# A change to a kernel

A Trainium2 kernel in raw Bass. Each change is traced through the code before it is run; then its result is given, and at the end why.

## The inputs

The reference program's inputs, by name, type and shape:

~~~text
x: float32 [16, 64, 128, 128]
L0_conv_bias: float32 [1, 64, 1, 1]
L0_conv_up_filter: float32 [12, 12]
L0_conv_dn_filter: float32 [12, 12]
L1_conv_ln1_w: float32 [1, 64, 1, 1]
L1_conv_ln1_b: float32 [1, 64, 1, 1]
L1_conv_pw1_w: float32 [128, 64]
L1_conv_pw1_b: float32 [128]
L1_conv_dw_w: float32 [128, 1, 3, 3]
L1_conv_dw_b: float32 [128]
L1_conv_sca_w: float32 [64, 64]
L1_conv_sca_b: float32 [64]
L1_conv_pw2_w: float32 [64, 64]
L1_conv_pw2_b: float32 [64]
L1_conv_ln2_w: float32 [1, 64, 1, 1]
L1_conv_ln2_b: float32 [1, 64, 1, 1]
L1_conv_pw3_w: float32 [128, 64]
L1_conv_pw3_b: float32 [128]
L1_conv_pw4_w: float32 [64, 64]
L1_conv_pw4_b: float32 [64]
L1_conv_beta1: float32 [1, 64, 1, 1]
L1_conv_beta2: float32 [1, 64, 1, 1]
~~~

## The kernel

This version passes the check below. Parts that the changes do not touch are left out, as marked.

~~~python
from contextlib import ExitStack
import concourse.bass as bass
from concourse import mybir
F32 = mybir.dt.float32
F32R = mybir.dt.float32r
BF16 = mybir.dt.bfloat16
I32 = mybir.dt.int32
ALU = mybir.AluOpType
ACT = mybir.ActivationFunctionType
AX = mybir.AxisListType
P = 128
UP = 2 * P
# ... lines 13 to 19 left out
LN_EPS = 1e-6
def build(nc, x, bias, up_filter, dn_filter, ln1_w, ln1_b, pw1_w, pw1_b, dw_w, dw_b, sca_w, sca_b,
          pw2_w, pw2_b, ln2_w, ln2_b, pw3_w, pw3_b, pw4_w, pw4_b, beta1, beta2, out):
    B, C, H, W = x.shape
    assert (C, H, W) == (64, P, P) and tuple(up_filter.shape) == (TAPS, TAPS)
    IMGS = B * C
    STEPS = IMGS // 2
    HW = H * W
    HALF = HW // 2
    CHUNK_ROWS = 16
    CHUNKS = H // CHUNK_ROWS
    BLOCK_ROWS = 4
    BLOCKS = CHUNK_ROWS // BLOCK_ROWS
    N = BLOCK_ROWS * W
    TAIL = HALF // N
    TILE = P // 2
    UP_N = W + 6
# ... lines 37 to 42 stand in the diff
    l0_half = l0_out.rearrange("n (s r) w -> s n (r w)", s=2)
    out_half = out.rearrange("b c (s r) w -> s (b c) (r w)", s=2)
    with ExitStack() as ctx:
        def sb(name, shape, dt=F32):
            return ctx.enter_context(nc.sbuf_tensor(name, shape, dt))
        def sem(name):
            return ctx.enter_context(nc.semaphore(name))
        bank = [ctx.enter_context(nc.psum_tensor(f"bank{i}", [P, 512], F32)) for i in range(8)]
        stage = sb("stage", [P, 2, 2 * N])
        stage_home = stage[:, :, :].rearrange("p s n -> p (s n)")
        taken = [0]
        def prep_only(pattern, **dims):
# ... lines 55 to 58 left out
            assert taken[0] <= stage_home.shape[-1]
# ... lines 60 to 71 left out
        gate = sb("gate", [P, HALF])
# ... lines 73 to 120 left out
        swap = sb("swap", [P, P])
        diag_of = sb("diag_of", [P, P], I32)
        part_of = sb("part_of", [P, P], I32)
        w_nat = prep_only("p (n a c) -> p n a c", n=5, a=2, c=C)
# ... lines 125 to 139 left out
        w3_part = sb("w3_part", [P, 2, 2, P], F32R)
        w4_part = sb("w4_part", [P, 2, P], F32R)
# ... lines 142 to 148 stand in the diff
        ln1ab = sb("ln1ab", [P, 2])
        ln2ab = sb("ln2ab", [P, 2])
        bias3 = sb("bias3", [P, 2])
        gsum = sb("gsum", [P, CHUNKS * BLOCKS // 2])
# ... lines 153 to 167 left out
        x_biased = sem("x_biased")
# ... lines 169 to 179 left out
        y_stored = [sem(f"y_stored{i}") for i in range(2)]
# ... lines 181 to 185 left out
        g_biased = sem("g_biased")
# ... lines 187 to 189 left out
        g_down_done = sem("g_down_done")
        g_y_ready = sem("g_y_ready")
# ... lines 192 to 204 stand in the diff
        split_done = sem("split_done")
        conv_done = sem("conv_done")
        tgate_ready = sem("tgate_ready")
        gate_done = sem("gate_done")
        bn1_done = sem("bn1_done")
# ... lines 210 to 215 stand in the diff
        std_ready = sem("std_ready")
        ln1_ready = sem("ln1_ready")
        ln2_ready = sem("ln2_ready")
        gtot_ready = sem("gtot_ready")
        sca_done = sem("sca_done")
        attn_ready = sem("attn_ready")
# ... lines 222 to 241 left out
        block = ctx.enter_context(nc.Block())
        def tap_bank(t):
# ... lines 244 to 257 stand in the diff
        def each_unit(eng, unit, lag):
            for u in range(4):
                unit(u, u % 2, True, u >= 1)
            with eng.Fori(2, UNITS // 2) as i:
                for k in range(2):
                    unit(i * 2 + k, k, True, True)
            if lag:
                unit(UNITS, 0, False, True)
        def by_rank(eng, separable, general):
            eng.wait_ge(rank_known, 1)
            flag = eng.value_load(is_rank1[0:1, 0:1], min_val=0, max_val=1)
            with eng.If(flag > 0):
                separable()
            with eng.Else():
                general()
        def each_batch(eng, batch):
            batch(0, True, False, B > 1)
            if B > 2:
                batch(1, True, True, True)
            if B > 3:
                with eng.Fori(0, B - 3) as i:
                    batch(i + 2, True, True, True)
            if B > 1:
                batch(B - 1, True, True, False)
            batch(B, False, True, False)
        SLOTS = CHUNKS * BLOCKS
# ... lines 284 to 296 stand in the diff
                sp.dma_start(filt[:, f, :, :].rearrange("p a b -> p (a b)"),
                             src.rearrange("a b -> (a b)").partition_broadcast(P)).then_inc(filt_landed, 16)
            sp.dma_start(bias_bc[:, 0, :],
                         bias.rearrange("a c h w -> (a c h w)").partition_broadcast(P)).then_inc(filt_landed, 16)
            def load(u, slot, wait):
                if wait:
                    sp.wait_ge(x_biased, u - 1)
                sp.dma_start(raw[:, slot, :, :], x_rows[:, bass.ds(u * 4, 4), :]).then_inc(x_landed[slot], 16)
            def store(u, slot):
                sp.wait_ge(y_ready, u * 2 + 2)
                sp.dma_start(l0_rows[:, bass.ds(u * 4, 4), :], y[:, slot, :, :]).then_inc(y_stored[slot], 16)
            def load_chunk(b, c, slot, wait=True):
                q = b * CHUNKS + c
                if wait:
                    sp.wait_ge(split_done, (q - 1) * len(PIECES))
                    sp.wait_ge(pair_top, q - 1)
                    sp.wait_ge(pair_bottom, q - 1)
                    sp.wait_ge(col_lower, q - 1)
                    sp.wait_ge(col_upper, q - 1)
                    sp.sem_inc(sp_waited, 1)
                lo = 1 if c == 0 else 0
                n = CHUNK_ROWS + 2 - lo - (1 if c == CHUNKS - 1 else 0)
                row = 0 if c == 0 else c * CHUNK_ROWS - 1
# ... lines 320 to 345 stand in the diff
                    sp.wait_ge(y_stored[slot], 16 * (UNITS // 2))
            def general():
                def unit(u, slot, now, before):
                    if now:
                        if not (isinstance(u, int) and u < 2):
                            sp.wait_ge(g_biased, u - 1)
                        sp.dma_start(raw2[:, slot, :, :], x_rows[:, bass.ds(u * 4, 4), :]
                                     ).then_inc(g_landed[slot], 16)
                    if before:
                        sp.wait_ge(g_y_ready, u)
                        sp.dma_start(l0_rows[:, bass.ds(u * 4 - 4, 4), :], y2[:, 1 - slot, :, :]
                                     ).then_inc(g_stored[1 - slot], 16)
# ... lines 358 to 373 stand in the diff
                    sp.sem_inc(sp_waited, 1)
                for s in range(2):
                    sp.dma_start(res[64 * s:64 * s + 64, q * 4 * N:(q + 1) * 4 * N],
                                 l0_half[s, bass.ds(b * C, C), q * 4 * N:(q + 1) * 4 * N]
                                 ).then_inc(res_landed[q], 16)
            def store_out(b, q):
                slot = q % 2
                sp.wait_ge(outb_ready, b * TAIL + q * 2 + 2)
                sp.sem_inc(sp_waited, 1)
                for s in range(2):
                    sp.dma_start(out_half[s, bass.ds(b * C, C), q * 2 * N:(q + 1) * 2 * N],
# ... lines 385 to 393 stand in the diff
                def residuals(*parts):
                    for q in parts if conv else ():
                        load_res(b, q)
                for c in range(CHUNKS):
                    if conv and c + 2 < CHUNKS:
# ... lines 399 to 418 stand in the diff
                        residuals(1)
                    if c == 7:
                        stores(5, 6)
                        residuals(2)
                stores(7)
                residuals(3)
            each_batch(sp, batch)
            for slot in range(2):
                sp.wait_ge(out_stored[slot], 32 * B * (TAIL // 4))
        @block.gpsimd
        def _(pool):
            for lo, n, base, step, per_row in ((0, UP, PAD_LO + 1, -1, 2), (UP, P, PAD_LO, -2, 1),
                                               (UP + P, P, P + PAD_LO, -2, 1)):
                pool.iota(tap_of[:, lo:lo + n], [[step, n]], base=base,
# ... lines 433 to 444 left out
            def prep(ins):
                made[0] += 1
                ins.then_inc(pool_prep, 1)
# ... lines 448 to 457 left out
            pool.sem_inc(taps_ready, 1)
# ... lines 459 to 471 left out
            pool.sem_inc(corr_ready, 1)
# ... lines 473 to 487 left out
            if B > 1:
                pool.wait_ge(bias_spread, B - 1)
            bias_flat = bias_bc[:, :, :].rearrange("p b c -> p (b c)")
            def separable():
                def unit(u, slot, now, before):
# ... lines 493 to 495 left out
                    pool.tensor_tensor(biased[:, slot, :, :], raw[:, slot, :, :],
                                       bias_flat[:, bass.ds(u * 4, 4)].unsqueeze(2).to_broadcast([P, 4, W]),
                                       ALU.add).then_inc(x_biased, 1)
                each_unit(pool, unit, False)
            def general():
# ... lines 501 to 503 left out
                def unit(u, slot, now, before):
# ... lines 505 to 507 left out
                    pool.tensor_tensor(x_pad[:, slot, :, 3:3 + W], raw2[:, slot, :, :],
                                       bias_flat[:, bass.ds(u * 4, 4)].unsqueeze(2).to_broadcast([P, 4, W]),
                                       ALU.add).then_inc(g_biased, 1)
# ... lines 511 to 515 left out
            pool.memset(paired[C:P, :, CHUNK_ROWS + 1, :].bitcast(F32), 0.0).then_inc(pads_zeroed, 1)
            pool.wait_ge(pads_zeroed, 3)
            def split_lo(b, c, piece):
                slot, q = c % 2, b * CHUNKS + c
                lo, hi = PIECES[piece]
                if c == 0:
                    lo = max(lo, 1)
                if c == CHUNKS - 1:
                    hi = min(hi, CHUNK_ROWS + 1)
                if piece == 0:
                    pool.wait_ge(split_hi, q + 1)
                pool.tensor_tensor(split[C:P, slot, lo:hi, 1:W + 1], rawc[C:P, slot, lo:hi, :],
                                   split[C:P, slot, lo:hi, 1:W + 1], ALU.subtract).then_inc(split_done, 1)
                pool.wait_ge(split_done, q * len(PIECES) + piece + 1)
            def tail_lo(source, hi_ready, n, slot, done):
                pool.wait_ge(hi_ready, n + 1)
                pool.tensor_tensor(part[:, slot, 1, :], source, part[:, slot, 0, :],
                                   ALU.subtract).then_inc(done, 1)
                pool.wait_ge(done, n + 1)
# ... lines 535 to 556 left out
        def _(pe):
# ... lines 558 to 577 left out
            def step(g, u, k, live):
                top, bottom = (k - 1) % 2, k % 2
                if live[0]:
                    if k % 2 == 0:
                        pe.wait_ge(x_biased, u + 1)
# ... lines 583 to 622 left out
                if live[3]:
                    h, par = g - 3, (k - 3) % 2
                    pe.wait_ge(z_ready, h * 2 + 2)
                    if not (isinstance(h, int) and h < 1):
# ... lines 627 to 640 left out
                             ident[:, :], start=True, stop=True)
            for n, dst in ((2, bank[7][:, 3 * P:3 * P + C]), (3, bank[7][:, 3 * P + C:4 * P]), (4, bank[4][:, 0:C])):
# ... lines 643 to 652 stand in the diff
                def unit(u, slot, now, before):
                    if now:
                        pe.wait_ge(g_biased, u + 1)
                        for q in range(2):
                            for h in range(2):
                                acc = bank[2 * q + h]
                                if not (isinstance(u, int) and u < 1):
# ... lines 660 to 667 left out
                    if before:
                        pe.wait_ge(g_z_ready, u * 4)
                        if not (isinstance(u, int) and u < 2):
                            pe.wait_ge(g_y_ready, u - 1)
                        n = 0
                        for t in range(PAIRS):
                            q = (t + 1) % 2
                            at = 3 + (t - 5 - q) // 2
                            for h in range(2):
                                mm = nc.tensor.matmul(bank[4][:, :], band2[:, t, UP + h * P:UP + (h + 1) * P],
                                                      z_pad[:, 1 - slot, q, h, :, at:at + W],
                                                      start=(n == 0), stop=(n == 2 * PAIRS - 1))
# ... lines 680 to 685 stand in the diff
                slot, q, n = c % 2, b * CHUNKS + c, b * SLOTS + i
                if j == 0:
# ... lines 688 to 692 left out
                if not (isinstance(b, int) and b == 0 and i < 3):
                    pe.wait_ge(gate_done, n - (1, 1, 4)[i] if i < 3 else n - 2)
                acc = bank[i % 3]
                def window(tile, t):
                    lo = BLOCK_ROWS * j + t // 3
                    return tile[:, slot, lo:lo + BLOCK_ROWS, t % 3:t % 3 + W]
# ... lines 699 to 711 left out
                if i == SLOTS - 1:
                    nc.tensor.matmul(acc[:, N - W:N], corr_part[:, :], edge_bottom[:, :],
# ... lines 714 to 718 left out
            def swap_stats(n):
# ... lines 720 to 726 stand in the diff
                nc.tensor.matmul(acc[:, :], w[:, 1, :], data[:, 0, :], start=True, stop=False)
                nc.tensor.matmul(acc[:, :], w[:, 0, :], data[:, 0, :], start=False, stop=False)
                return nc.tensor.matmul(acc[:, :], w[:, 0, :], data[:, 1, :], start=False, stop=True)
            def pw2_block(b, j):
                if j >= 2:
                    pe.wait_ge(x2_ready, b * TAIL + j - 1)
                elif not (isinstance(b, int) and b == 0):
# ... lines 734 to 736 left out
            def ffn_block(b, j):
# ... lines 738 to 743 left out
                if j < TAIL:
                    pe.wait_ge(x2_parts, n + 1)
                    if not (isinstance(b, int) and b == 0 and j < 1):
                        pe.wait_ge(tgate2_ready, n)
                    three_terms(bank[5], w3_part[:, :, 1, :], part[:, j % 2, :, :]).then_inc(u2_done, 1)
                    if not (isinstance(b, int) and b == 0 and j < 1):
                        pe.wait_ge(gate2_ready, n)
                    three_terms(bank[6], w3_part[:, :, 0, :], part[:, j % 2, :, :]).then_inc(u1_done, 1)
# ... lines 752 to 766 stand in the diff
                        pe.wait_ge(gtot_ready, b)
                        nc.tensor.matmul(bank[7][:, 4:5], wsca[:, :], gtot[:, :], start=True,
                                         stop=True).then_inc(sca_done, 1)
                    if tail and PW2_AT <= i < LN2_AT:
                        if i == PW2_AT:
                            pe.wait_ge(w2_ready, 3 * b)
                        for j in range(2):
                            pw2_block(b - 1, 2 * (i - PW2_AT) + j)
                    if tail and FFN_AT <= i < FFN_AT + TAIL + 2:
                        if i == FFN_AT:
                            pe.wait_ge(w3_ready, 3 * b)
                        ffn_block(b - 1, i - FFN_AT)
            each_batch(pe, batch)
        @block.scalar
        def _(act):
# ... lines 782 to 784 left out
            for n, (src, rows) in enumerate(((pw1_w, P), (pw3_w, P), (pw2_w, C), (pw4_w, C), (sca_w, C))):
                for s in range(2):
                    act.dma_start(w_nat[0:rows, n, s, :], src[:, :]).then_inc(const_landed, 16)
            def col_load(n, src, lo=0):
                for s in range(2):
                    act.dma_start(col[64 * s:64 * s + 64, n:n + 1], src[lo:lo + C, :]).then_inc(vector_landed, 16)
            vec4 = "a c h w -> c (a h w)"
            col_load(LN1W, ln1_w.rearrange(vec4))
            col_load(LN1B, ln1_b.rearrange(vec4))
# ... lines 794 to 805 left out
            def step(g, u, k, live):
                def scale_up(c):
                    h, par = g - 2, k % 2
                    act.wait_ge(s2_done, h * 2 + 1 + c)
                    if c == 0 and not (isinstance(h, int) and h < 2):
                        act.wait_ge(s3_done, h - 1)
                    nc.scalar.activation(z[:, par, c, :, :].rearrange("p m u -> p (m u)"),
                                         bank[(1, 5)[par] + c][:, :], ACT.Copy, scale=SLOPE).then_inc(z_scaled, 1)
                if live[2]:
                    for c in range(2):
                        scale_up(c)
                if live[0]:
                    act.wait_ge(s1_done, g + 1)
                    if not (isinstance(g, int) and g < 2):
                        act.wait_ge(s2_done, g * 2 - 2)
                    nc.scalar.activation(s1[:, k % 2, :, :].rearrange("p m u -> p (m u)"), bank[0][:, :],
                                         ACT.Copy).then_inc(s1_out, 1)
# ... lines 823 to 836 left out
            def norm_chunk(b, c):
                slot = c % 2
                lo, hi = (1 if c == 0 else 0), CHUNK_ROWS + (1 if c == CHUNKS - 1 else 2)
                act.wait_ge(chunk_landed[slot], b * (16 * CHUNKS) + (c - slot) * 16 + 32)
                flat = rawc[:, slot, lo:hi, :].rearrange("p r w -> p (r w)")
                nc.scalar.activation(flat, flat, ACT.Identity, bias=ln1ab[:, 1:2],
                                     scale=ln1ab[:, 0:1]).then_inc(chunk_normed, 1)
            def pair_chunk(b, c):
                slot, q = c % 2, b * CHUNKS + c
                lo, hi = (1 if c == 0 else 0), CHUNK_ROWS + (1 if c == CHUNKS - 1 else 2)
                act.wait_ge(chunk_normed, q + 1)
# ... lines 848 to 856 left out
            def gate_block(b, i):
# ... lines 858 to 861 left out
                nc.scalar.activation(t_gate[:, i % 2, :], bank[i % 3][C:P, :], ACT.Identity,
                                     bias=col_o[C:P, 2:3]).then_inc(tgate_ready, 1)
            def sqrt_var(n):
                act.wait_ge(var_ready, n + 1)
                nc.scalar.activation(lnt[:, 4:5], lnt[:, 3:4], ACT.Sqrt).then_inc(std_ready, 1)
# ... lines 867 to 871 left out
            def x2_hi(b, j):
# ... lines 873 to 875 left out
                nc.scalar.activation(part[:, j % 2, 0, :], res[:, j * N:(j + 1) * N],
                                     ACT.Copy).then_inc(x2_hi_ready, 1)
            def ffn_block(b, j):
# ... lines 879 to 885 left out
                if j < TAIL:
                    act.wait_ge(u2_done, n + 1)
                    if not (isinstance(b, int) and b == 0 and j < 2):
# ... lines 889 to 891 left out
                if j >= 3:
                    o = j - 3
# ... lines 894 to 900 stand in the diff
            pair_chunk(0, 0)
            col_chunk(0, 0)
            norm_chunk(0, 1)
            def batch(b, conv, tail, nxt):
                for i in range(SLOTS):
                    if tail and i == 0:
                        act.wait_ge(gate_done, b * SLOTS)
# ... lines 908 to 916 left out
                    if conv and i < SPLIT_AT or nxt and i >= SPLIT_AT:
# ... lines 918 to 921 left out
                    if nxt and i == LN1_AT + 2:
                        act.wait_ge(ln1_ready, b + 2)
# ... lines 924 to 926 left out
                    if tail and PW2_AT <= i < PW2_AT + TAIL // 2 - 2:
                        for j in range(2):
                            gate_hi(b - 1, 2 * (i - PW2_AT) + 4 + j)
                    if tail and i == 0:
                        act.wait_ge(sca_done, b)
# ... lines 932 to 945 stand in the diff
        @block.vector
        def _(dve):
            made = [0]
            def prep(ins):
                made[0] += 1
                ins.then_inc(dve_prep, 1)
# ... lines 952 to 954 left out
            for f in range(2):
                c0 = filt[:, f, CENTRE, CENTRE:CENTRE + 1]
                prep(nc.vector.reciprocal(recip[:, f:f + 1], c0))
                prep(nc.vector.tensor_scalar(ratio[:, f, :, :], filt[:, f, :, :], recip[:, f:f + 1], None, ALU.mult))
                prep(nc.vector.tensor_tensor(
                    resid[:, f, :, :], ratio[:, f, :, CENTRE:CENTRE + 1].to_broadcast([P, TAPS, TAPS]),
                    ratio[:, f, CENTRE:CENTRE + 1, :].to_broadcast([P, TAPS, TAPS]), ALU.mult))
# ... lines 962 to 979 left out
            dve.sem_inc(rank_known, 1)
            dve.wait_ge(tap_index, 13)
            for a in range(2):
                for lo, hi, f in ((0, UP, 0), (UP, BAND, 1)):
                    for t in range(PAIRS):
                        ins = nc.vector.tensor_scalar(masked[:, t, lo:hi], tap_of[:, lo:hi], float(t),
# ... lines 986 to 989 left out
            dve.sem_inc(bands_ready, 1)
# ... lines 991 to 996 left out
            def weights_out(n):
# ... lines 998 to 1016 left out
                if n == 5:
# ... lines 1018 to 1032 left out
                    dve.sem_inc(consts_ready, 1)
            def step(g, u, k, live):
                def leaky_up(c):
                    h, par = g - 2, k % 2
                    dve.wait_ge(z_scaled, h * 2 + 1 + c)
                    zc = z[:, par, c, :, :].rearrange("p m u -> p (m u)")
                    nc.vector.tensor_tensor(zc, zc, bank[(1, 5)[par] + c][:, :], ALU.max).then_inc(z_ready, 1)
                if live[2]:
                    for c in range(2):
                        leaky_up(c)
                if live[4]:
                    h, kk = g - 4, k % 4
                    slot, pos = kk // 2, 2 * (kk % 2)
                    dve.wait_ge(s4_done, h + 1)
                    if kk % 2 == 0 and not (isinstance(h, int) and h < 4):
                        dve.wait_ge(y_stored[slot], (h - kk) * 4)
                    nc.vector.tensor_copy(y[:, slot, pos:pos + 2, :].rearrange("p m w -> p (m w)"),
                                          bank[4][:, 0:2 * W]).then_inc(y_ready, 1)
                if live[3]:
                    h, par = g - 3, (k - 3) % 2
                    dve.wait_ge(s3_done, h + 1)
                    if not (isinstance(h, int) and h < 2):
                        dve.wait_ge(s4_done, h - 1)
                    nc.vector.tensor_copy(s3[:, par, :, :, :].rearrange("p k m h -> p (k m h)"),
                                          bank[3][:, :]).then_inc(s3_out, 1)
            def general():
                made2 = [0]
                def link(ins):
                    made2[0] += 1
                    ins.then_inc(g_chain, 1)
                    dve.wait_ge(g_chain, made2[0])
# ... lines 1064 to 1071 left out
                for f in range(2):
                    for s in range(PAIRS):
                        for t in range(PAIRS):
                            ins = nc.vector.tensor_scalar(masked2[:, t, :], tap_of[:, f * UP:(f + 1) * UP],
                                                          float(t), pairs2[:, f, t, s:s + 1],
                                                          ALU.is_equal, ALU.mult)
                        link(ins)
                        link(nc.vector.tensor_reduce(band2[:, s, f * UP:(f + 1) * UP],
                                                     masked2[:, :, :].rearrange("p t o -> p o t"), AX.X, ALU.add))
                dve.sem_inc(g_bands, 1)
                def unit(u, slot, now, before):
# ... lines 1083 to 1089 left out
                    if before:
                        dve.wait_ge(g_down_done, u)
                        if not (isinstance(u, int) and u < 3):
                            dve.wait_ge(g_stored[1 - slot], (u + slot) * 8 - 16)
# ... lines 1094 to 1126 stand in the diff
                    dve.wait_ge(ln_chain, n * CHAIN + count[0])
                dve.wait_ge(mv_ready, n + 1)
                dve.wait_ge(mv_swapped, n + 1)
                link(nc.vector.tensor_tensor(lnt[:, 0:2], mv[:, :], bank[7][:, 0:2], ALU.add))
                link(nc.vector.tensor_tensor(lnt[:, 2:3], mv[:, 0:1], bank[7][:, 0:1], ALU.subtract))
                link(nc.vector.tensor_scalar(lnt[:, 2:3], lnt[:, 2:3], lnt[:, 2:3], 0.25, ALU.mult, ALU.mult))
                link(nc.vector.tensor_scalar(lnt[:, 1:2], lnt[:, 1:2], 0.5, LN_EPS, ALU.mult, ALU.add))
                nc.vector.tensor_tensor(lnt[:, 3:4], lnt[:, 1:2], lnt[:, 2:3], ALU.add).then_inc(var_ready, 1)
                dve.wait_ge(std_ready, n + 1)
                link(nc.vector.reciprocal(lnt[:, 5:6], lnt[:, 4:5]))
                link(nc.vector.tensor_tensor(ab[:, 0:1], lnt[:, 5:6], col[:, w:w + 1], ALU.mult))
# ... lines 1138 to 1150 stand in the diff
                if not (isinstance(b, int) and b == 0 and c < 2):
                    dve.wait_ge(conv_done, (q - 1) * BLOCKS)
                if c == 0:
                    nc.vector.memset(split[:, slot, 0, :].bitcast(F32), 0.0)
                    nc.vector.memset(paired[0:C, slot, 0, :].bitcast(F32), 0.0)
                if c == CHUNKS - 1:
                    nc.vector.memset(split[:, slot, CHUNK_ROWS + 1, :].bitcast(F32), 0.0)
                    nc.vector.memset(paired[0:C, slot, CHUNK_ROWS + 1, :].bitcast(F32), 0.0)
                    nc.vector.memset(paired[C:P, slot, CHUNK_ROWS, :].bitcast(F32), 0.0)
                    nc.vector.memset(col_pair[:, slot, CHUNK_ROWS - 1, :].bitcast(F32), 0.0)
                dve.wait_ge(chunk_normed, q + 1)
                nc.vector.tensor_copy(split[:, slot, lo:hi, 1:W + 1], rawc[:, slot, lo:hi, :]).then_inc(split_hi, 1)
            def pair_chunk(b, c):
                slot, q = c % 2, b * CHUNKS + c
                hi = CHUNK_ROWS + (1 if c == CHUNKS - 1 else 2)
                nc.vector.tensor_copy(paired[C:P, slot, 0:hi - 1, 1:W + 1],
                                      rawc[C:P, slot, 1:hi, :]).then_inc(pair_bottom, 1)
                rows = CHUNK_ROWS - (1 if c == CHUNKS - 1 else 0)
                nc.vector.tensor_copy(col_pair[C:P, slot, 0:rows, :],
                                      rawc[C:P, slot, 2:2 + rows, :]).then_inc(col_upper, 1)
# ... lines 1171 to 1181 left out
            def pw2_pair(b, j0):
                for j in (j0, j0 + 1):
# ... lines 1184 to 1188 left out
                    nc.vector.scalar_tensor_tensor(out=xb, in0=bank[3 + j % 2][:, :],
                                                   scalar=col[:, BETA1:BETA1 + 1], in1=xb,
                                                   op0=ALU.mult, op1=ALU.add).then_inc(x2_ready, 1)
                for j in (j0, j0 + 1):
                    dve.wait_ge(x2_ready, b * TAIL + j + 1)
                    nc.vector.bn_stats(stats2[:, j, :], res[:, j * N:(j + 1) * N]).then_inc(bn2_done, 1)
            def gate_ffn(b, j):
# ... lines 1196 to 1198 left out
                if not (isinstance(b, int) and b == 0 and j < 2):
                    dve.wait_ge(gate2_parts, n - 1)
                nc.vector.scalar_tensor_tensor(out=gate2[:, j % 2, :], in0=bank[6][:, :],
                                               scalar=bias3[:, 0:1], in1=t_gate2[:, j % 2, :],
                                               op0=ALU.add, op1=ALU.mult).then_inc(gate2_ready, 1)
            def gate_ffn_lo(b, j):
                dve.wait_ge(gate2_hi_ready, b * TAIL + j + 1)
                nc.vector.tensor_tensor(part[:, 2 + j % 2, 1, :], gate2[:, j % 2, :],
                                        part[:, 2 + j % 2, 0, :], ALU.subtract).then_inc(gate2_parts, 1)
            def add_ffn(b, o):
                slot = o // 2 % 2
                dve.wait_ge(pw4_done, b * TAIL + o + 1)
                if o % 2 == 0 and not (isinstance(b, int) and b == 0 and o < 4):
                    dve.wait_ge(out_stored[slot], b * (8 * TAIL) + o // 4 * 32)
                nc.vector.scalar_tensor_tensor(out=t_out[:, slot, o % 2, :], in0=bank[3 + o % 2][:, :],
# ... lines 1214 to 1222 stand in the diff
            def batch(b, conv, tail, nxt):
                for i in range(SLOTS):
# ... lines 1225 to 1227 left out
                    if conv and i < SPLIT_AT or nxt and i >= SPLIT_AT:
# ... lines 1229 to 1232 left out
                    if tail and i == 0:
                        dve.wait_ge(attn_ready, b)
                        nc.vector.tensor_scalar(wbd2_b[:, :], wbd2[:, :], attn[:, :], None,
                                                ALU.mult).then_inc(w2_ready, 1)
                        dve.wait_ge(w2_ready, 3 * b - 2)
                        nc.vector.tensor_copy(w2_part[:, 0, :], wbd2_b[:, :]).then_inc(w2_ready, 1)
                        dve.wait_ge(w2_ready, 3 * b - 1)
                        nc.vector.tensor_tensor(w2_part[:, 1, :], wbd2_b[:, :], w2_part[:, 0, :],
# ... lines 1241 to 1255 stand in the diff
                        dve.wait_ge(b3_done, b)
                        nc.vector.tensor_tensor(bias3[:, :], bank[7][:, 8:10], col[:, PW3B1:PW3B2 + 1],
                                                ALU.add).then_inc(w3_ready, 1)
# ... lines 1259 to 1261 left out
                        nc.vector.tensor_tensor(w3_part[:, 1, :, :], wbd3_b[:, :, :], w3_part[:, 0, :, :],
                                                ALU.subtract).then_inc(w3_ready, 1)
                    if tail and 0 <= i - FFN_AT - 2 < TAIL:
                        add_ffn(b - 1, i - FFN_AT - 2)
# ... lines 1266 to 1275 stand in the diff
            each_batch(dve, batch)
NAMES = ["x", "L0_conv_bias", "L0_conv_up_filter", "L0_conv_dn_filter", "L1_conv_ln1_w", "L1_conv_ln1_b",
# ... lines 1278 to 1295 left out
~~~

## The check

Each version is built for the chip and then run in the instruction-level simulator with its race detector on. The run must end, and the outputs must be finite and agree with the reference within bounds. A version can fail by a data race, a semaphore race, a deadlock, NaN or inf, wrong values, a read of memory that it has not written, or a refusal by the build. The simulator fills memory that was never written with NaN and refuses most reads of bytes that still belong to an earlier tile.

## Change 1, to the kernel above

~~~diff
--- before.py
+++ after.py
@@ -37,6 +37,10 @@
     UP_AT = (0, UP - UP_N)
     DOWN_N = W // 2 + 4
     DOWN_AT = (0, W - DOWN_N)
+    UNITS_PER = C // 4
+    EARLY = B - 2
+    STAGES = 4
+    assert UNITS_PER == TAIL and B > 3
     l0_out = nc.dram_tensor("l0_out", [IMGS, H, W], F32, kind="Internal").ap()
     x_rows = x.rearrange("b c h w -> h (b c) w")
     l0_rows = l0_out.rearrange("n h w -> h n w")
@@ -142,7 +146,11 @@
         col = sb("col", [P, 16])
         LN1W, LN1B, SCAB, PW2B, LN2W, LN2B, PW3B1, PW3B2, PW4B, BETA1, BETA2, OUTB = range(12)
         col_o = sb("col_o", [P, 4])
-        stats1 = sb("stats1", [P, TAIL, 6])
+        stats1 = gate[:, 0:EARLY * TAIL * 6].rearrange("p (v k) -> p v k", k=6)
+        late1 = sb("late1", [P, (B - EARLY) * TAIL, 6])
+        mv1 = sb("mv1", [P, B, 2])
+        ln1t = sb("ln1t", [P, 8, B])
+        ln1_all = sb("ln1_all", [P, B, 2])
         stats2 = sb("stats2", [P, TAIL, 6])
         mv = sb("mv", [P, 2])
         lnt = sb("lnt", [P, 8])
@@ -192,13 +200,12 @@
         g_stored = [sem(f"g_stored{i}") for i in range(2)]
         pe_prep = sem("pe_prep")
         res_landed = [sem(f"res_landed{i}") for i in range(4)]
-        stage_landed = [sem(f"stage_landed{i}") for i in range(2)]
+        stage_landed = [sem(f"stage_landed{i}") for i in range(STAGES)]
         pads_zeroed = sem("pads_zeroed")
         pair_top = sem("pair_top")
         pair_bottom = sem("pair_bottom")
         col_lower = sem("col_lower")
         col_upper = sem("col_upper")
-        first_landed = sem("first_landed")
         chunk_landed = [sem(f"chunk_landed{i}") for i in range(2)]
         chunk_normed = sem("chunk_normed")
         split_hi = sem("split_hi")
@@ -210,6 +217,11 @@
         ln_chain = sem("ln_chain")
         stats_made = sem("stats_made")
         sp_waited = sem("sp_waited")
+        mv1_ready = sem("mv1_ready")
+        mv1_swapped = sem("mv1_swapped")
+        var1_ready = sem("var1_ready")
+        std1_ready = sem("std1_ready")
+        ln1_chain = sem("ln1_chain")
         mv_ready = sem("mv_ready")
         mv_swapped = sem("mv_swapped")
         var_ready = sem("var_ready")
@@ -244,14 +256,24 @@
             return bank[5 + t // 4][:, t % 4 * P:t % 4 * P + P]
         def tap_staged(t):
             return t_gate2[:, t // 4, t % 4 * P:t % 4 * P + P] if t < 8 else tap_bank(t)
-        def each_step(eng, step, lags):
+        LATE = 2 * UNITS_PER
+        def stage_slot(v):
+            return stage[:, v // 2, v % 2 * N:(v % 2 + 1) * N]
+        def each_step(eng, step, lags, beside=None):
             def live(g):
                 return [0 <= g - lag < STEPS for lag in range(lags)]
             for g in range(8):
                 step(g, g // 2, g % 4, live(g))
-            with eng.Fori(2, STEPS // 4) as i:
+            plain = LATE // 2 if beside else STEPS // 4
+            with eng.Fori(2, plain) as i:
                 for k in range(4):
                     step(i * 4 + k, i * 2 + k // 2, k, [True] * lags)
+            if beside:
+                with eng.Fori(LATE // STAGES, UNITS // STAGES) as i:
+                    for k in range(2 * STAGES):
+                        step(i * 8 + k, i * 4 + k // 2, k % 4, [True] * lags)
+                        if k % 2 == 1:
+                            beside(i - LATE // STAGES, k // 2)
             for g in range(STEPS, STEPS + lags - 1):
                 step(g, g // 2, g % 4, live(g))
         UNITS = IMGS // 4
@@ -284,13 +306,10 @@
         PW2_AT = 2
         LN2_AT = PW2_AT + TAIL // 2
         FFN_AT = LN2_AT + 3
-        BN1_AT = LN2_AT - 1
-        LN1_AT = BN1_AT + TAIL
+        LN1_AT = LN2_AT - 1 + TAIL
         SPLIT_AT = SLOTS - BLOCKS
         PIECES = ((0, 6), (6, 12), (12, CHUNK_ROWS + 2))
         PIECE_AT = ((0,), (1,), (2,), ())
-        def ln2_index(b):
-            return 2 * b if not (isinstance(b, int) and b == B) else 2 * B - 1
         @block.sync
         def _(sp):
             for f, src in enumerate((up_filter, dn_filter)):
@@ -320,26 +339,38 @@
                 for s in range(2):
                     sp.dma_start(rawc[64 * s:64 * s + 64, slot, lo:lo + n, :],
                                  l0_out[bass.ds(b * C, C), row:row + n, :]).then_inc(chunk_landed[slot], 16)
-            def load_first(biased_count, early):
-                if early:
-                    for slot in range(2):
-                        sp.wait_ge(y_stored[slot], 16 * (C // 8))
+            def load_stage(b, j):
+                v, slot = b * TAIL + j, j % STAGES
+                sp.wait_ge(bn1_done, v + 1)
+                sp.sem_inc(sp_waited, 1)
                 for s in range(2):
-                    sp.dma_start(gate[64 * s:64 * s + 64, :], l0_half[s, 0:C, :]).then_inc(first_landed, 16)
-                load_chunk(0, 0, 0, False)
-                sp.wait_ge(biased_count, UNITS)
-                load_chunk(0, 1, 1, False)
+                    sp.dma_start(stage_slot(slot)[64 * s:64 * s + 64, :],
+                                 l0_half[s, bass.ds(b * C, C), j * N:(j + 1) * N]).then_inc(stage_landed[slot], 16)
             def separable():
                 AHEAD = 4
                 for u in range(AHEAD + 2):
                     load(u, u % 2, u >= 2)
                     if u >= AHEAD:
                         store(u - AHEAD, u % 2)
-                with sp.Fori(3, UNITS // 2) as i:
+                with sp.Fori(3, LATE // 2) as i:
                     for k in range(2):
                         load(i * 2 + k, k, True)
                         store(i * 2 + k - AHEAD, k)
-                load_first(x_biased, True)
+                for slot in range(2):
+                    sp.wait_ge(y_stored[slot], 8 * UNITS_PER)
+                load_chunk(0, 0, 0, False)
+                with sp.Fori(0, EARLY) as b:
+                    for j in range(UNITS_PER):
+                        u = b * UNITS_PER + (j + LATE)
+                        load(u, j % 2, True)
+                        store(u - AHEAD, j % 2)
+                        if j == 0:
+                            for slot in range(2):
+                                sp.wait_ge(y_stored[slot], b * (8 * UNITS_PER) + 8 * UNITS_PER)
+                            sp.sem_inc(sp_waited, 1)
+                        load_stage(b, j)
+                sp.wait_ge(x_biased, UNITS)
+                load_chunk(0, 1, 1, False)
                 for u in range(UNITS - AHEAD, UNITS):
                     store(u, u % 2)
                 for slot in range(2):
@@ -358,16 +389,13 @@
                 each_unit(sp, unit, True)
                 for slot in range(2):
                     sp.wait_ge(g_stored[slot], 16 * (UNITS // 2))
-                load_first(g_biased, False)
+                load_chunk(0, 0, 0, False)
+                sp.wait_ge(g_biased, UNITS)
+                load_chunk(0, 1, 1, False)
+                with sp.Fori(0, EARLY) as b:
+                    for j in range(TAIL):
+                        load_stage(b, j)
             by_rank(sp, separable, general)
-            def load_stage(b, q):
-                slot = q % 2
-                sp.wait_ge(bn1_done, b * TAIL + q * 2 - 2)
-                sp.sem_inc(sp_waited, 1)
-                for s in range(2):
-                    sp.dma_start(stage[64 * s:64 * s + 64, slot, :],
-                                 l0_half[s, bass.ds(b * C, C), q * 2 * N:(q + 1) * 2 * N]
-                                 ).then_inc(stage_landed[slot], 16)
             def load_res(b, q):
                 if not (isinstance(b, int) and b == 0):
                     sp.wait_ge(sum_ready, b * TAIL - TAIL + q * 4 + 4)
@@ -385,9 +413,6 @@
                                  t_out[64 * s:64 * s + 64, slot, :, :].rearrange("p a n -> p (a n)")
                                  ).then_inc(out_stored[slot], 16)
             def batch(b, conv, tail, nxt):
-                def stages(*parts):
-                    for q in parts if nxt else ():
-                        load_stage(b + 1, q)
                 def stores(*parts):
                     for q in parts if tail else ():
                         store_out(b - 1, q)
@@ -399,20 +424,13 @@
                         load_chunk(b, c + 2, c % 2)
                     elif nxt and c + 2 >= CHUNKS:
                         load_chunk(b + 1, c + 2 - CHUNKS, c % 2)
-                    if c == 1:
-                        stages(0, 1)
-                    if c == 2:
-                        stages(2)
-                    if c == 3:
-                        stages(3, 4)
+                    if isinstance(b, int) and b == 0:
+                        for j in range(4):
+                            load_stage(EARLY + c // 4, c % 4 * 4 + j)
                     if c == 4:
-                        stages(5)
                         stores(0)
-                        stages(6)
                     if c == 5:
-                        stores(1)
-                        stages(7)
-                        stores(2)
+                        stores(1, 2)
                         residuals(0)
                     if c == 6:
                         stores(3, 4)
@@ -643,10 +661,19 @@
                 mm = nc.tensor.matmul(dst, w_nat[0:C, n, :, :].rearrange("p a c -> p (a c)"),
                                       ident[0:C, 0:C], start=True, stop=True)
             mm.then_inc(pe_prep, 1)
+            def swap_first(n, lo, hi):
+                pe.wait_ge(mv1_ready, n + 1)
+                nc.tensor.matmul(bank[7][:, 16:16 + 2 * (hi - lo)], swap[:, :],
+                                 mv1[:, lo:hi, :].rearrange("p b s -> p (b s)"), start=True,
+                                 stop=True).then_inc(mv1_swapped, 1)
+            def step_and_swap(g, u, k, live):
+                step(g, u, k, live)
+                if isinstance(g, int) and g == STEPS + 1:
+                    swap_first(0, 0, EARLY)
             def separable():
                 pe.wait_ge(bands_ready, 1)
                 pe.wait_ge(taps_staged, 2)
-                each_step(pe, step, 5)
+                each_step(pe, step_and_swap, 5)
             def general():
                 pe.wait_ge(g_bands, 1)
                 pe.wait_ge(g_zeroed, 2)
@@ -680,6 +707,7 @@
                                 n += 1
                         mm.then_inc(g_down_done, 1)
                 each_unit(pe, unit, True)
+                swap_first(0, 0, EARLY)
             by_rank(pe, separable, general)
             def conv_block(b, i):
                 c, j = i // BLOCKS, i % BLOCKS
@@ -720,7 +748,6 @@
                 pe.wait_ge(mv_ready, n + 1)
                 nc.tensor.matmul(bank[7][:, 0:2], swap[:, :], mv[:, :], start=True,
                                  stop=True).then_inc(mv_swapped, 1)
-            swap_stats(0)
             pe.wait_ge(consts_ready, 1)
             pe.wait_ge(pads_zeroed, 3)
             def three_terms(acc, w, data):
@@ -752,15 +779,15 @@
             def batch(b, conv, tail, nxt):
                 for i in range(SLOTS):
                     if tail and i == LN2_AT + 2:
-                        swap_stats(ln2_index(b))
+                        swap_stats(b - 1)
                     if tail and i == FFN_AT:
                         pe.wait_ge(ln2_ready, b)
                         for o in range(2):
                             mm = nc.tensor.matmul(bank[7][:, 8 + o:9 + o], wbd3[:, o, :], ln2ab[:, 1:2],
                                                   start=True, stop=True)
                         mm.then_inc(b3_done, 1)
-                    if nxt and i == LN1_AT + 2:
-                        swap_stats(b * 2 + 1)
+                    if isinstance(b, int) and b == 1 and i == 1:
+                        swap_first(1, EARLY, B)
                     if conv:
                         conv_block(b, i)
                     if tail and i == 0:
@@ -894,7 +921,10 @@
                     act.wait_ge(sum_ready, n - 2)
                     nc.scalar.activation(t_out[:, o // 2 % 2, o % 2, :], t_out[:, o // 2 % 2, o % 2, :],
                                          ACT.Identity, bias=col[:, OUTB:OUTB + 1]).then_inc(outb_ready, 1)
-            sqrt_var(0)
+            def sqrt_first(n, lo, hi):
+                act.wait_ge(var1_ready, n + 1)
+                nc.scalar.activation(ln1t[:, 4, lo:hi], ln1t[:, 3, lo:hi], ACT.Sqrt).then_inc(std1_ready, 1)
+            sqrt_first(0, 0, EARLY)
             act.wait_ge(ln1_ready, 1)
             norm_chunk(0, 0)
             act.wait_ge(pads_zeroed, 3)
@@ -932,14 +962,14 @@
                         nc.scalar.activation(attn[:, :], bank[7][:, 4:5], ACT.Sigmoid,
                                              bias=col[:, SCAB:SCAB + 1]).then_inc(attn_ready, 1)
                     if tail and i == LN2_AT + 1:
-                        sqrt_var(ln2_index(b))
+                        sqrt_var(b - 1)
                     if tail and FFN_AT <= i < FFN_AT + TAIL + 3:
                         ffn_block(b - 1, i - FFN_AT)
                     c = i // BLOCKS + 2
                     if conv and i % BLOCKS == 2 and c < CHUNKS:
                         norm_chunk(b, c)
-                    if nxt and i == LN1_AT + 1:
-                        sqrt_var(b * 2 + 1)
+                    if isinstance(b, int) and b == 1 and i == 1:
+                        sqrt_first(1, EARLY, B)
                     if nxt and i == SPLIT_AT + 2:
                         norm_chunk(b + 1, 1)
             each_batch(act, batch)
@@ -1094,33 +1124,73 @@
                         nc.vector.tensor_copy(y2[:, 1 - slot, :, :].rearrange("p m w -> p (m w)"),
                                               bank[4][:, :]).then_inc(g_y_ready, 1)
                 each_unit(dve, unit, True)
-            def bn_first(j):
-                if j == 0:
-                    dve.wait_ge(first_landed, 32)
-                nc.vector.bn_stats(stats1[:, j, :], gate[:, j * N:(j + 1) * N]).then_inc(bn1_done, 1)
+            dve.sem_inc(bn1_done, STAGES)
+            def bn1(group, slot):
+                dve.wait_ge(stage_landed[slot], group * 32 + 32)
+                nc.vector.bn_stats(stats1[:, bass.ds(group * STAGES + slot, 1), :].rearrange("p a b -> p (a b)"),
+                                   stage_slot(slot)).then_inc(bn1_done, 1)
+            def bn1_late(n):
+                v = EARLY * TAIL + n
+                dve.wait_ge(stage_landed[v % STAGES], v // STAGES * 32 + 32)
+                nc.vector.bn_stats(late1[:, n, :], stage_slot(v % STAGES)).then_inc(bn1_done, 1)
+            def gather_first(stats, lo, hi):
+                dve.wait_ge(bn1_done, STAGES + hi * TAIL)
+                for b in range(lo, hi):
+                    ins = nc.vector.bn_aggr(mv1[:, b, :], stats[:, (b - lo) * TAIL:(b - lo + 1) * TAIL, :].rearrange(
+                        "p a b -> p (a b)"))
+                ins.then_inc(mv1_ready, 1)
+            def coefs_first(n, lo, hi):
+                done = [8 * n]
+                def link(ins):
+                    done[0] += 1
+                    ins.then_inc(ln1_chain, 1)
+                    dve.wait_ge(ln1_chain, done[0])
+                def term(k):
+                    return ln1t[:, k, lo:hi]
+                def mean_or_var(k):
+                    return bank[7][:, 16:16 + 2 * (hi - lo)].rearrange("p (b s) -> p b s", s=2)[:, :, k]
+                dve.wait_ge(mv1_ready, n + 1)
+                dve.wait_ge(mv1_swapped, n + 1)
+                nc.vector.tensor_tensor(term(0), mv1[:, lo:hi, 0], mean_or_var(0), ALU.add)
+                nc.vector.tensor_tensor(term(1), mv1[:, lo:hi, 1], mean_or_var(1), ALU.add)
+                link(nc.vector.tensor_tensor(term(2), mv1[:, lo:hi, 0], mean_or_var(0), ALU.subtract))
+                link(nc.vector.scalar_tensor_tensor(out=term(2), in0=term(2), scalar=0.25, in1=term(2),
+                                                    op0=ALU.mult, op1=ALU.mult))
+                link(nc.vector.tensor_scalar(term(1), term(1), 0.5, LN_EPS, ALU.mult, ALU.add))
+                nc.vector.tensor_tensor(term(3), term(1), term(2), ALU.add).then_inc(var1_ready, 1)
+                dve.wait_ge(std1_ready, n + 1)
+                link(nc.vector.reciprocal(term(5), term(4)))
+                link(nc.vector.tensor_scalar(ln1_all[:, lo:hi, 0], term(5), col[:, LN1W:LN1W + 1], None, ALU.mult))
+                link(nc.vector.scalar_tensor_tensor(out=term(6), in0=term(0), scalar=-0.5, in1=ln1_all[:, lo:hi, 0],
+                                                    op0=ALU.mult, op1=ALU.mult))
+                link(nc.vector.tensor_scalar(ln1_all[:, lo:hi, 1], term(6), col[:, LN1B:LN1B + 1], None, ALU.add))
+            def use_first(b):
+                nc.vector.tensor_copy(ln1ab[:, :], ln1_all[:, bass.ds(b, 1), :].rearrange("p a b -> p (a b)")
+                                      ).then_inc(ln1_ready, 1)
             def separable():
                 def step_and_stats(g, u, k, live):
                     step(g, u, k, live)
                     if isinstance(g, int) and 2 <= g < 2 + OUT_PARTS:
                         weights_out(g - 2)
-                    if isinstance(g, int) and g >= STEPS:
-                        for j in range(6 * (g - STEPS), min(6 * (g - STEPS) + 6, TAIL)):
-                            bn_first(j)
-                each_step(dve, step_and_stats, 5)
+                    if isinstance(g, int) and g == STEPS:
+                        gather_first(stats1, 0, EARLY)
+                each_step(dve, step_and_stats, 5, bn1)
             def general_and_stats():
                 made[0] = before_paths
                 for n in range(OUT_PARTS):
                     weights_out(n)
                 general()
-                for j in range(TAIL):
-                    bn_first(j)
+                with dve.Fori(0, EARLY * TAIL // STAGES) as i:
+                    for slot in range(STAGES):
+                        bn1(i, slot)
+                gather_first(stats1, 0, EARLY)
             by_rank(dve, separable, general_and_stats)
             CHAIN = 9
-            def halves_stats(n, stats):
+            def halves_stats():
                 dve.sem_inc(stats_made, 1)
-                nc.vector.bn_aggr(mv[:, :], stats[:, :, :].rearrange("p a b -> p (a b)")).then_inc(mv_ready, 1)
-            def norm_coefs(n, w, b_, ab, ready):
-                count = [0]
+                nc.vector.bn_aggr(mv[:, :], stats2[:, :, :].rearrange("p a b -> p (a b)")).then_inc(mv_ready, 1)
+            def norm_coefs(n):
+                count, w, b_, ab = [0], LN2W, LN2B, ln2ab
                 def link(ins):
                     count[0] += 1
                     ins.then_inc(ln_chain, 1)
@@ -1138,13 +1208,7 @@
                 link(nc.vector.tensor_scalar(lnt[:, 6:7], lnt[:, 0:1], -0.5, None, ALU.mult))
                 link(nc.vector.tensor_tensor(lnt[:, 6:7], lnt[:, 6:7], ab[:, 0:1], ALU.mult))
                 link(nc.vector.tensor_tensor(ab[:, 1:2], lnt[:, 6:7], col[:, b_:b_ + 1], ALU.add))
-                dve.sem_inc(ready, 1)
-            def bn1(b, j):
-                slot = j // 2 % 2
-                if j % 2 == 0:
-                    dve.wait_ge(stage_landed[slot], (b - 1) * (8 * TAIL) + (j // 4 + 1) * 32)
-                nc.vector.bn_stats(stats1[:, j, :], stage[:, slot, j % 2 * N:(j % 2 + 1) * N]
-                                   ).then_inc(bn1_done, 1)
+                dve.sem_inc(ln2_ready, 1)
             def split_chunk(b, c):
                 slot, q = c % 2, b * CHUNKS + c
                 lo, hi = (1 if c == 0 else 0), CHUNK_ROWS + (1 if c == CHUNKS - 1 else 2)
@@ -1214,9 +1278,8 @@
                                                scalar=col[:, BETA2:BETA2 + 1],
                                                in1=res[:, o * N:(o + 1) * N],
                                                op0=ALU.mult, op1=ALU.add).then_inc(sum_ready, 1)
-            dve.wait_ge(bn1_done, TAIL)
-            halves_stats(0, stats1)
-            norm_coefs(0, LN1W, LN1B, ln1ab, ln1_ready)
+            coefs_first(0, 0, EARLY)
+            use_first(0)
             dve.wait_ge(pads_zeroed, 3)
             split_chunk(0, 0)
             pair_chunk(0, 0)
@@ -1241,15 +1304,19 @@
                                                 ALU.subtract).then_inc(w2_ready, 1)
                     if conv:
                         gate_block(b, i, tail)
-                    if nxt and BN1_AT <= i < BN1_AT + TAIL:
-                        bn1(b + 1, i - BN1_AT)
+                    if isinstance(b, int) and b == 0:
+                        bn1_late(i)
+                    if isinstance(b, int) and b == 0 and i == SLOTS - 1:
+                        gather_first(late1, EARLY, B)
+                    if isinstance(b, int) and b == 1 and i == 1:
+                        coefs_first(1, EARLY, B)
                     if tail and PW2_AT <= i < LN2_AT:
                         pw2_pair(b - 1, 2 * (i - PW2_AT))
                     if tail and i == LN2_AT:
                         dve.wait_ge(bn2_done, b * TAIL)
-                        halves_stats(ln2_index(b), stats2)
+                        halves_stats()
                     if tail and i == LN2_AT + 1:
-                        norm_coefs(ln2_index(b), LN2W, LN2B, ln2ab, ln2_ready)
+                        norm_coefs(b - 1)
                     if tail and i == LN2_AT + 2:
                         for o in range(2):
                             nc.vector.tensor_scalar(wbd3_b[:, o, :], wbd3[:, o, :], ln2ab[:, 0:1], None, ALU.mult)
@@ -1266,10 +1333,8 @@
                     if tail and not conv and 0 <= i - FFN_AT - 1 < TAIL:
                         gate_ffn_lo(b - 1, i - FFN_AT - 1)
                     if nxt and i == LN1_AT:
-                        dve.wait_ge(bn1_done, (b + 2) * TAIL)
-                        halves_stats(b * 2 + 1, stats1)
-                    if nxt and i == LN1_AT + 1:
-                        norm_coefs(b * 2 + 1, LN1W, LN1B, ln1ab, ln1_ready)
+                        dve.wait_ge(chunk_normed, (b + 1) * CHUNKS)
+                        use_first(b + 1)
                 if conv:
                     dve.wait_ge(gate_done, (b + 1) * SLOTS)
                     nc.vector.tensor_reduce(gtot[:, :], gsum[:, :], AX.X, ALU.add).then_inc(gtot_ready, 1)
~~~

### Trace

1. The hunks, in order.
   - Constants: adds `EARLY = B - 2`, `STAGES = 4`, `UNITS_PER`.
   - Buffers: `stats1` becomes a view of `gate`. New are `late1`, `mv1`, `ln1t`, `ln1_all`.
   - Semaphores: four `stage_landed`. `first_landed` goes. `mv1_ready`, `mv1_swapped`, `var1_ready`, `std1_ready`, `ln1_chain` are new.
   - `each_step` gets a `beside` loop, and `BN1_AT` and `ln2_index` go.
   - SP: `load_first` goes. `load_stage` runs beside the units, in the general path and in batch 0.
   - PE: `swap_first` writes `bank[7][:, 16:...]`. `swap_stats` is renumbered.
   - ACT: `sqrt_first`.
   - DVE: `bn1`, `bn1_late`, `gather_first`, `coefs_first`, `use_first`. LN2 coefficients keep `CHAIN = 9`, and the batch body is rearranged.

2. Loop ranges. C = 64 gives `UNITS_PER` 16, and HALF/N = 8192/512 gives TAIL 16. LATE = 32 units.
   - The plain loop `Fori(2, 16)` covers steps 8..63. The `beside` loop runs i = 8..4B-1, steps 64..32B-1.
   - `beside(i - 8, k // 2)` gives groups 0..4B-9, so 16(B-2) statistics, equal to `EARLY * TAIL`. The ranges agree.

3. Are the stage slots reused safely? DVE gives `sem_inc(bn1_done, STAGES)`, and SP waits `bn1_done >= v + 1`.
   - v = 0..3 pass on the credit.
   - v = 4 needs 5, the credit plus statistic 0, which is the reader of slot 0.
   - Later, v needs statistic v-4. The two DMAs give 32 per slot, and DVE waits `group * 32 + 32`. Only one pair per slot is in flight, so partial increments cannot fill the count. Closed.

4. Does a stage read of `l0_out` come before its stores? At j = 0 of b, SP has issued stores through unit 16b+28 and waits `y_stored[slot] >= 128b + 128`, eight stores per slot per batch. DVE refills a `y` slot only after `dve.wait_ge(y_stored[slot], (h - kk) * 4)`, so each slot has one store in flight. The rows of batch b have landed.

5. Can DVE and SP block each other in that phase? After step g = 2u+1, DVE has produced y through h = 2u-3, then waits for stage v = u-32. SP issues that after `store(u - 4)`, which needs h = 2u-7. `load(u)` needs `x_biased >= u-1`, which depends only on earlier units. The stage needs statistic v-4. No cycle follows.

6. Who used `stage` and `gate` before? `prep_only` places setup data in `stage`. The first stage load follows `y_stored >= 128`, which DVE reaches after steps past 8, behind the last `weights_out` at step 7. What else shares `gate` or `rawc` is in left-out lines, so nothing is concluded there.

7. The first statistics handover. `gather_first(stats1, 0, EARLY)` at DVE step STEPS waits `4 + 16*EARLY`, all of the credit and statistics, and gives `mv1_ready` 1. PE swaps after its step STEPS+1. DVE's step STEPS needs only PE work of step STEPS or earlier, so neither holds the other.

8. Late statistics. `bn1_late(i)` for i = 0..31 uses v = 16(B-2)+i. SP issues four loads per chunk over eight chunks, 32 in all. `gather_first(late1, EARLY, B)` waits 4+16B after i = 31, and 16B statistics plus 4 exist. `late1` holds 32 rows. Closed.

9. PE at b = 1. At i = 0 the SCA matmul writes `bank[7][:, 4:5]` and ACT reads it for the sigmoid. At i = 1 `swap_first(1, EARLY, B)` waits only `mv1_ready >= 2`, given in batch 0, and writes `bank[7][:, 16:20]`. Does any wait put ACT's read first? The printed wait that implies `attn_ready` is `w2_ready` at i = 2, one block later. By the Trainium skill (PSUM) two engines in one bank and quadrant at once collide even on disjoint columns. This stays a possible conflict, depending on timing and on whether ACT is late.

10. The new chain counter: does the base of `coefs_first` agree with its number of links? The code is `done = [8 * n]`, and each `link` adds 1 to `done[0]`, increments `ln1_chain` by 1 and waits `ln1_chain >= done[0]`. The links are:
   - 1: the subtract into term 2;
   - 2: the 0.25 square;
   - 3: term 1 scaled with LN_EPS;
   - 4: the reciprocal into term 5;
   - 5: `ln1_all[..., 0]`;
   - 6: the -0.5 product into term 6;
   - 7: `ln1_all[..., 1]`.

   The sums into terms 0 and 1 carry no increment, and the add into term 3 increments `var1_ready` instead. One call therefore makes seven increments.

11. Running both calls.
   - `coefs_first(0, 0, EARLY)`: done goes 0 to 7, waits 1..7, the semaphore ends at 7. It passes.
   - `coefs_first(1, EARLY, B)`: done starts at 8. The first link raises `ln1_chain` from 7 to 8 and waits for `ln1_chain >= 9`.

   No other printed line increments `ln1_chain`. It is declared in this change, and its only `then_inc` is in this `link`. DVE itself would issue the next increment, behind its own wait. So DVE stops there for ever.

   As a comparison, `norm_coefs` has 9 links (two sums or differences, two scalings, reciprocal, scale, three for the bias), matching `CHAIN = 9`. The left-out lines there hold none of the new chain.

12. Is the second call reached? `each_batch` issues `batch(1, True, True, True)` with an integer 1 when B > 2, and the assertion demands B > 3. At i = 1 the call runs. Its earlier waits, `mv1_ready >= 2` and `mv1_swapped >= 2`, can be met. After the stall DVE never gives `var1_ready` 2, so ACT stops in `sqrt_first(1, ...)`, then PE stops on `x2_ready`, and SP on the chunk counters.

13. Remaining places. `use_first(b + 1)` waits `chunk_normed >= (b+1)*CHUNKS`, so ACT has normed all chunks of b before `ln1ab` changes. `swap_stats(b - 1)` and `norm_coefs(b - 1)` count 0..B-1, matching one `mv_ready` per tail. In `ln1t`, the unlinked terms 0 and 1 precede a linked instruction on the same FIFO engine.

14. Weighing. The bank 7 overlap of step 9 is possible on some schedules. The chain shortfall of steps 10 and 11 holds on every schedule: seven increments against a base of eight. The forecast is a hang in batch 1 at i = 1, with DVE waiting for the ninth count when only eight exist.

Verdict before the run: it deadlocks (chance of passing: 3 in 100).

### Result

The version failed with a data race.

~~~text
PsumBankConflict: PSUM bank conflict (core 0): Activation READ(bank7) and the earlier PE WRITE(bank7) both use PSUM bank 7, partitions 0-31, and nothing orders them: the earlier instruction is PE instruction #18947 and engine Activation is only synchronized with PE instructions through #18946.
Prior Instruction I-4541 :  PE Matmult wait:S[mv1_ready]>=2 out=[dt.float32@bank7_set+16:[[512, 128], [1, 4]]] in=[dt.float32@mv1_set+28:[[32, 128], [1, 4]], dt.float32@swap_set:[[128, 128], [1, 128]]] start_tensor_calc=True stop_tensor_calc=True tile_size=(128, 128) tile_position=(0, 0)  update:S[mv1_swapped]++1
Current Instruction I-8022 : ACT Activation wait:S[sca_done]>=1 out=[dt.float32@attn_set:[[1, 128], [1, 1]]] in=[dt.float32@bank7_set+4:[[512, 128], [1, 1]], dt.float32@col_set+2:[[16, 128], [1, 1]], 1, 0] func=ActivationFunctionType.Sigmoid  update:S[attn_ready]++1
~~~

## Trying a fix

Step 9 found this: PE #18947, `swap_first(1, EARLY, B)`, writes bank7+16 after only `mv1_ready` 2, while ACT's Sigmoid reads bank7+4. PE must first wait for `attn_ready` 1. The hang of steps 10 and 11 needs its base changed from 8 to 7 per call.

~~~diff
--- before.py
+++ after.py
@@ -788,4 +788,5 @@
                         mm.then_inc(b3_done, 1)
                     if isinstance(b, int) and b == 1 and i == 1:
+                        pe.wait_ge(attn_ready, 1)
                         swap_first(1, EARLY, B)
                     if conv:
@@ -1141,5 +1142,5 @@
                 ins.then_inc(mv1_ready, 1)
             def coefs_first(n, lo, hi):
-                done = [8 * n]
+                done = [7 * n]
                 def link(ins):
                     done[0] += 1
~~~

The sigmoid's own increment now precedes the second swap, and DVE reads the swapped columns only after `mv1_swapped` 2, so the three engines take bank 7 in turn. The second chain waits for 8 to 14, which its links supply. The new PE wait needs only the SCA matmul already issued at `i == 0`, so a cycle is unlikely. A fault further on in batch 1, which neither earlier fault let show, remains the main risk. Chance of passing: 85 in 100.

The patched version passed the check.

The run passed with both edits in place, so neither is proven alone; the patched version was not run on a chip. The patch cures the fault by adding a real order. PE gives up some overlap: `conv_block(1, 1)` and `conv_block(1, 2)` now wait behind the sigmoid. The swap could also follow `pe.wait_ge(w2_ready, 3 * b)`, with its partners moved alike. The forecast's "needs only the SCA matmul" leaves out the rest of ACT's queue before the sigmoid. The printed `act.wait_ge(gate_done, b * SLOTS)` adds nothing, because PE waits for `gtot_ready` before the SCA matmul, and DVE gives that only after the same count of `gate_done`. Other ACT lines before the sigmoid are left out, so that no cycle runs through them rests on the passing run.

## Why change 1 failed

The rule comes from the message and from the Trainium skill (PSUM): two engines in one bank and quadrant at once raise `PSUM_COLLISION`, disjoint columns included, and colliding reads mostly get wrong data. A chip is harmed whenever the two accesses overlap in time. That was not run.

Before the change, in every batch that runs a sigmoid (`tail` true), the swaps in the batch loop, at `LN2_AT + 2` and `LN1_AT + 2`, stood after `pe.wait_ge(w2_ready, 3 * b)`, which orders PE after the sigmoid. Change 1 puts `swap_first(1, EARLY, B)` at `i == 1` of batch 1, ahead of that wait at `i == PW2_AT`.

The trace in hindsight. Step 9 found the right pair and the missing order, but step 14 ranked it wrongly. It called the overlap "possible on some schedules", although the check asks whether anything orders the accesses. Step 9 had found no such wait, so the finding did not depend on ACT being late. The last sentence of step 9 makes the same slip.

Step 14 also never compared the positions of the two faults. DVE must pass `dve.wait_ge(attn_ready, b)` at i = 0 of batch 1 before it reaches `coefs_first(1, EARLY, B)` at i = 1. The sigmoid therefore runs before the hang can begin, and the swap needs nothing from the stalled chain. The printed code showed both facts.

Steps 10 and 11 hold on a recount. The hang itself was not run, because the race stopped the simulator first. The patched version no longer has that fault: it reads `done = [7 * n]`.

To carry over. When an access to a PSUM bank is added or moved, look for waits that order it against every access, read or write, that another engine makes to the same bank and quadrant, even at other columns. Before ranking a certain hang first, check whether the stalled engine must first pass a wait that the conflicting access satisfies.
